# A change to a kernel

A Trainium2 kernel in raw Bass. Each change is traced through the code before it is run; then its result is given, and at the end why.

## The inputs

From the reference program:

~~~python
kernel_name = 'mk_dlrm_tower_d1_rec_r8_07d3df'
~~~

The reference program's inputs, by name, type and shape:

~~~text
dense_ctx: float32 [512, 16]
ids: int32 [512, 27]
tbl_0: float32 [1250, 128]
tbl_1: float32 [125000, 128]
tbl_2: float32 [1000, 128]
tbl_3: float32 [1000, 128]
tbl_4: float32 [12500, 128]
tbl_5: float32 [1250, 128]
tbl_6: float32 [1250, 128]
tbl_7: float32 [1250, 128]
tbl_8: float32 [12500, 128]
tbl_9: float32 [1250, 128]
tbl_10: float32 [1250, 128]
tbl_11: float32 [12500, 128]
tbl_12: float32 [1000, 128]
tbl_13: float32 [1250, 128]
tbl_14: float32 [12500, 128]
tbl_15: float32 [12500, 128]
tbl_16: float32 [1000, 128]
tbl_17: float32 [1000, 128]
tbl_18: float32 [12500, 128]
tbl_19: float32 [1000, 128]
tbl_20: float32 [12500, 128]
tbl_21: float32 [12500, 128]
tbl_22: float32 [1250, 128]
tbl_23: float32 [1250, 128]
tbl_24: float32 [1000, 128]
tbl_25: float32 [1000, 128]
tbl_26: float32 [1250, 128]
W_top1: float32 [367, 512]
b_top1: float32 [512]
W_top2: float32 [512, 256]
b_top2: float32 [256]
W_top3: float32 [256, 1]
~~~

## The kernel

This version passes the check below.

~~~python
import concourse.bass as bass
import concourse.mybir as mybir
from contextlib import ExitStack
F32 = mybir.dt.float32
F32R = mybir.dt.float32r
I32 = mybir.dt.int32
I16 = mybir.dt.int16
ALU = mybir.AluOpType
ACT = mybir.ActivationFunctionType
P = 128
BATCH, D, DENSE = 512, 128, 16
H1, H2 = 512, 256
ROWS = [1250, 125000, 1000, 1000, 12500, 1250, 1250, 1250, 12500, 1250, 1250, 12500, 1000, 1250,
        12500, 12500, 1000, 1000, 12500, 1000, 12500, 12500, 1250, 1250, 1000, 1000, 1250]
NF = len(ROWS)
BLOCKS = BATCH // P
TP = P
NS = 12
SMALL = ([f for f in range(NF) if ROWS[f] == 1000] + [f for f in range(NF) if ROWS[f] == 1250])[:NS]
BIG = [f for f in range(NF) if f not in SMALL]
ORDER = BIG + SMALL[-1:] + SMALL[:-1]
NB = len(BIG)
SLOT = [ORDER.index(f) for f in SMALL]
COLS = [slice(0, BATCH)] * (NS - 1) + [slice(P, BATCH)]
WIDTH = [cols.stop - cols.start for cols in COLS]
CHUNKS = [-(-ROWS[f] // TP) for f in SMALL]
MAXCH = max(CHUNKS)
PIECES = [[(0, 2), (2, 4), (4, CHUNKS[t])] if t == 0 else [(0, CHUNKS[t])] for t in range(NS)]
PIECE0 = [sum(len(p) for p in PIECES[:t]) for t in range(NS)]
RUN = 4
RUNS = [[(r, min(r + RUN, b)) for a, b in PIECES[t] for r in range(a, b, RUN)] for t in range(NS)]
RUNS_DONE = [sum(len(runs) for runs in RUNS[:t + 1]) for t in range(NS)]
RUN_OF = [n for n, run in enumerate(run for t in range(NS) for run in RUNS[t]) for _ in range(*run)]
KINDS = sorted(set(CHUNKS))
DONE = [sum(CHUNKS[:t + 1]) for t in range(NS)]
BYACT = [1, 2] * (NS // 2)
ACT_HOTS = [sum(BYACT[:t]) for t in range(NS)]
DVE_HOTS = [sum(CHUNKS[:t]) - ACT_HOTS[t] for t in range(NS)]
LOWAT = 1
RAWS, SPLITS, HOTS, EBANKS = 4, 3, 16, 3
GROUP = 4
GATHERED = [NB + 1] + [NB] * (BLOCKS - 1)
GROUPS = [[list(range(q, min(q + GROUP, GATHERED[c]))) for q in range(0, GATHERED[c], GROUP)]
          for c in range(BLOCKS)]
NG = len(GROUPS[0])
BEFORE = {2: (0, 0), 3: (0, 1), 5: (0, 2), 6: (0, 3), 8: (1, 0), 9: (1, 1), 10: (1, 2), 11: (1, 3)}
EMB_USES = ([use for t in range(NS) for use in ([BEFORE[t]] if t in BEFORE else []) + [t]]
            + [(2, 0), "z0", "z1", (2, 1), (2, 2), (2, 3), (3, 0), (3, 1), "z2", (3, 2), (3, 3), "z3"])
DVE_COPIES = [(2, NG - 1), (3, NG - 1)]
USE = {what: n for n, what in enumerate(EMB_USES)}
BLOCK_USES = [USE[NS - 2] + 1] + [max(USE[c, NG - 1], USE[NS - 1]) + 1 for c in range(1, BLOCKS)]
ND = NF - 1
FOLDS = ND // 2
NPAIR = FOLDS * NF
ZW = NPAIR + DENSE
KCH = [(k, min(P, ZW - k)) for k in range(0, ZW, P)]
LANES = 32
QUADS = P // LANES
GCOLS = LANES // 2 * ND
def pair_rows():
    rows = []
    for k in range(FOLDS):
        for p in range(NF):
            a, b = (p, k + 1) if p <= k else (NF - 1 - p, NF - 1 - k)
            i, j = sorted((ORDER[a], ORDER[b]))
            rows.append(j * (j - 1) // 2 + i)
    return rows + list(range(NPAIR, ZW))
def build(nc, ids, small_ids, small_tables, tables, dense, w1, b1, w2, b2, w3, out):
    ctx = ExitStack()
    with ctx:
        def sb(name, shape, dt=F32):
            return ctx.enter_context(nc.sbuf_tensor(name, shape, dt))
        def ps(name, shape):
            return ctx.enter_context(nc.psum_tensor(name, shape, F32))
        def sem(name):
            return ctx.enter_context(nc.semaphore(name))
        idx = sb("idx", [P, BLOCKS, NF], I32)
        sids = sb("sids", [TP, RAWS, BATCH], I16)
        raw = sb("raw", [TP, RAWS, MAXCH * D])
        hi = sb("hi", [TP, SPLITS, MAXCH * D], F32R)
        lo = sb("lo", [TP, SPLITS, MAXCH * D], F32R)
        hot = sb("hot", [TP, HOTS, BATCH], F32R)
        square = sb("square", [TP, 2, BATCH])
        negrow = sb("negrow", [TP, len(KINDS), MAXCH])
        rowid = sb("rowid", [TP, len(KINDS), MAXCH])
        ident = sb("ident", [P, P])
        upper = sb("upper", [P, FOLDS, NF])
        got = sb("got", [P, BLOCKS, NB + 1, D])
        et = sb("et", [P, BATCH, NF])
        dots = sb("dots", [P, ND, LANES])
        z = sb("z", [P, BLOCKS, ZW])
        zt = sb("zt", [P, len(KCH), P])
        h1t = sb("h1t", [P, H1 // P, P])
        h2t = sb("h2t", [P, H2 // P, P])
        y = sb("y", [P, BLOCKS])
        w1s = sb("w1s", [P, len(KCH), H1])
        w2s = sb("w2s", [P, H1 // P, H2])
        w3s = sb("w3s", [P, H2 // P])
        b1s = sb("b1s", [P, H1 // P])
        b2s = sb("b2s", [P, H2 // P])
        emb = [ps(f"emb{i}", [P, BATCH]) for i in range(EBANKS)]
        gram = ps("gram", [P, 2, 512])
        hid = [ps(f"hid{i}", [P, 2, 256]) for i in range(2)]
        tail = ps("tail", [P, 512])
        hid2 = [tail[:, 0:P], hid[0][:, 0, P:2 * P]]
        def group_views(c, g):
            slots = GROUPS[c][g]
            return (et[:, c * P:(c + 1) * P, slots[0]:slots[-1] + 1],
                    emb[USE[c, g] % EBANKS][:, 0:len(slots) * P].rearrange("p (q b) -> p b q", b=P))
        def uses_copied(engine, uses):
            by_dve = sum(what in DVE_COPIES for what in EMB_USES[:uses])
            zs = sum(isinstance(what, str) for what in EMB_USES[:uses])
            engine.wait_ge(emb_copied, uses - by_dve - zs)
            if by_dve:
                engine.wait_ge(emb_copied_dve, by_dve)
            if zs:
                engine.wait_ge(zt_copied, 2 * zs)
        def z_lines(c):
            return z[:, c, 0:NPAIR].rearrange("p (k i) -> p k i", i=NF)
        idx_in = sem("idx_in")
        table_in = [sem(f"table_in{n}") for n in range(sum(len(p) for p in PIECES))]
        sids_in = [sem(f"sids_in{t}") for t in range(NS)]
        dense_in = sem("dense_in")
        w1_in, w2_in, vec_in = sem("w1_in"), sem("w2_in"), sem("vec_in")
        filled, consts, rows_made = sem("filled"), sem("consts"), sem("rows_made")
        gram_cleared = sem("gram_cleared")
        hi_made, lo_made = sem("hi_made"), sem("lo_made")
        hot_made, act_hot_made, runs_used = sem("hot_made"), sem("act_hot_made"), sem("runs_used")
        squared, warmed = sem("squared"), sem("warmed")
        emb_full, emb_copied, emb_copied_dve = sem("emb_full"), sem("emb_copied"), sem("emb_copied_dve")
        gathered = [[sem(f"gathered{c}_{g}") for g in range(NG)] for c in range(BLOCKS)]
        gram_full, dots_made = sem("gram_full"), sem("dots_made")
        folded, z_made = sem("folded"), sem("z_made")
        zt_full, zt_copied = sem("zt_full"), sem("zt_copied")
        h1_full, h1_made = sem("h1_full"), sem("h1_made")
        h2_full, h2_made, h2_high_made = sem("h2_full"), sem("h2_made"), sem("h2_high_made")
        y_full, y_copied, y_out = sem("y_full"), sem("y_copied"), sem("y_out")
        block = ctx.enter_context(nc.Block())
        @block.sync
        def _(sp):
            sp.dma_start(idx[:, :, :], ids.rearrange("(p c) f -> p c f", c=BLOCKS)).then_inc(idx_in, 16)
            for t in range(NS):
                if t >= RAWS:
                    sp.wait_ge(runs_used, RUNS_DONE[t - RAWS])
                if t:
                    sp.dma_start(sids[:, t % RAWS, :], small_ids[t, :].partition_broadcast(TP)
                                 ).then_inc(sids_in[t], 16)
                for n, (a, b) in enumerate(PIECES[t]):
                    sp.dma_start(raw[:, t % RAWS, a * D:b * D],
                                 small_tables[t][:, a * D:b * D]
                                 ).then_inc(table_in[PIECE0[t] + n], 16)
                if t == RAWS:
                    sp.dma_start(z[:, :, NPAIR:ZW], dense.rearrange("(p c) d -> p c d", c=BLOCKS)).then_inc(dense_in, 16)
                    sp.dma_start(w1s[:, :, :], w1.rearrange("(n p) m -> p n m", p=P)).then_inc(w1_in, 16)
                    sp.dma_start(w2s[:, :, :], w2.rearrange("(k p) m -> p k m", p=P)).then_inc(w2_in, 16)
                    sp.dma_start(w3s[:, :], w3).then_inc(vec_in, 16)
                    sp.dma_start(b1s[:, :], b1).then_inc(vec_in, 16)
                    sp.dma_start(b2s[:, :], b2).then_inc(vec_in, 16)
            sp.wait_ge(y_copied, BLOCKS)
            sp.dma_start(out.rearrange("(p c) o -> p (c o)", c=BLOCKS), y[:, :]).then_inc(y_out, 16)
            sp.wait_ge(y_out, 16)
        @block.gpsimd
        def _(pool):
            for n, ch in enumerate(KINDS):
                nc.gpsimd.iota(rowid[:, n, 0:ch], pattern=[[1, ch]], base=0, channel_multiplier=ch,
                               allow_small_or_imprecise_dtypes=True).then_inc(rows_made, 1)
                nc.gpsimd.iota(negrow[:, n, 0:ch], pattern=[[-1, ch]], base=0, channel_multiplier=-ch,
                               allow_small_or_imprecise_dtypes=True).then_inc(rows_made, 1)
            nc.gpsimd.memset(ident[:, :], 0.0).then_inc(filled, 1)
            nc.gpsimd.memset(upper[:, :, :], 0.0).then_inc(filled, 1)
            pool.wait_ge(filled, 2)
            nc.gpsimd.affine_select(out=ident[:, :], in_=ident[:, :], compare_op=ALU.not_equal, fill=1.0,
                                    base=0, pattern=[[-1, P]], channel_multiplier=1).then_inc(consts, 1)
            nc.gpsimd.affine_select(out=upper[:, :, :], in_=upper[:, :, :], compare_op=ALU.is_ge, fill=1.0,
                                    base=0, pattern=[[1, FOLDS], [-1, NF]], channel_multiplier=0).then_inc(consts, 1)
            pool.wait_ge(idx_in, 16)
            for c in range(BLOCKS):
                for g, slots in enumerate(GROUPS[c]):
                    for q in slots:
                        pool.indirect_dma_start(got[:, c, q, :], None, tables[ORDER[q]][:, :],
                                                bass.IndirectOffsetOnAxis(idx[:, c, ORDER[q]:ORDER[q] + 1], 0)
                                                ).then_inc(gathered[c][g], 16)
        @block.scalar
        def _(act):
            def split_high(t):
                if t >= SPLITS:
                    act.wait_ge(runs_used, RUNS_DONE[t - SPLITS])
                for n, (a, b) in enumerate(PIECES[t]):
                    act.wait_ge(table_in[PIECE0[t] + n], 16)
                    nc.scalar.activation(hi[:, t % SPLITS, a * D:b * D], raw[:, t % RAWS, a * D:b * D],
                                         ACT.Copy).then_inc(hi_made, 1)
            def copy_small(t):
                act.wait_ge(runs_used, RUNS_DONE[t])
                nc.scalar.activation(et[:, COLS[t], SLOT[t]], emb[USE[t] % EBANKS][:, 0:WIDTH[t]], ACT.Copy).then_inc(emb_copied, 1)
            def copy_group(c, g):
                act.wait_ge(emb_full, c * NG + g + 1)
                nc.scalar.activation(*group_views(c, g), ACT.Copy).then_inc(emb_copied, 1)
            def one_hots(t):
                act.wait_ge(sids_in[t], 16)
                for i in range(BYACT[t]):
                    ch, m = CHUNKS[t] - BYACT[t] + i, ACT_HOTS[t] + i
                    if m == 0:
                        act.wait_ge(warmed, 1)
                    if m >= 2:
                        act.wait_ge(act_hot_made, m - 1)
                    nc.scalar.activation(square[:, m % 2, 0:WIDTH[t]], sids[:, t % RAWS, COLS[t]], ACT.Square,
                                         bias=negrow[:, KINDS.index(CHUNKS[t]), ch:ch + 1]
                                         ).then_inc(squared, 1)
                for i in range(BYACT[t]):
                    n, m = DONE[t] - BYACT[t] + i, ACT_HOTS[t] + i
                    act.wait_ge(squared, m + 1)
                    if n >= HOTS:
                        act.wait_ge(runs_used, RUN_OF[n - HOTS] + 1)
                    nc.scalar.activation(hot[:, n % HOTS, 0:WIDTH[t]], square[:, m % 2, 0:WIDTH[t]], ACT.Relu,
                                         bias=1.0, scale=-1.0).then_inc(act_hot_made, 1)
            def fold_first(c):
                act.wait_ge(dots_made, 2 * c + 1)
                nc.scalar.activation(z_lines(c), dots[:, 0:FOLDS, 0:NF], ACT.Copy).then_inc(folded, 1)
            def relu_1(c, half):
                act.wait_ge(h1_full, 2 * c + half + 1)
                for i in range(2):
                    m = 2 * half + i
                    last = nc.scalar.activation(h1t[:, m, :], hid[half][:, i, 0:P], ACT.Relu,
                                                bias=b1s[:, m:m + 1])
                last.then_inc(h1_made, 1)
            def relu_2(c):
                act.wait_ge(h2_full, 2 * c + 1)
                nc.scalar.activation(h2t[:, 0, :], hid2[0], ACT.Relu, bias=b2s[:, 0:1]).then_inc(h2_made, 1)
            act.dma_start(sids[:, 0, :], small_ids[0, :].partition_broadcast(TP)).then_inc(sids_in[0], 16)
            act.wait_ge(rows_made, 2 * len(KINDS))
            nc.scalar.activation(square[:, 0, 0:1], negrow[:, 0, 0:1], ACT.Square).then_inc(warmed, 1)
            split_high(0)
            one_hots(0)
            for t in range(NS):
                if t + 1 < NS:
                    split_high(t + 1)
                    one_hots(t + 1)
                if t in BEFORE:
                    copy_group(*BEFORE[t])
                copy_small(t)
            act.wait_ge(vec_in, 48)
            copy_group(2, 0)
            fold_first(0)
            relu_1(0, 0)
            fold_first(1)
            relu_1(0, 1)
            relu_2(0)
            copy_group(2, 1)
            relu_1(1, 0)
            copy_group(2, 2)
            relu_1(1, 1)
            relu_2(1)
            fold_first(2)
            copy_group(3, 0)
            copy_group(3, 1)
            relu_1(2, 0)
            copy_group(3, 2)
            relu_1(2, 1)
            relu_2(2)
            fold_first(3)
            relu_1(3, 0)
            relu_1(3, 1)
            relu_2(3)
        @block.vector
        def _(dve):
            nc.vector.memset(gram[:, :, :], 0.0).then_inc(gram_cleared, 1)
            dve.wait_ge(rows_made, 2 * len(KINDS))
            for t in range(NS):
                dve.wait_ge(sids_in[t], 16)
                for ch in range(CHUNKS[t] - BYACT[t]):
                    for n, (a, b) in enumerate(PIECES[t]):
                        if ch == a + LOWAT:
                            dve.wait_ge(hi_made, PIECE0[t] + n + 1)
                            nc.vector.tensor_tensor(
                                lo[:, t % SPLITS, a * D:b * D], raw[:, t % RAWS, a * D:b * D],
                                hi[:, t % SPLITS, a * D:b * D].bitcast(F32), ALU.subtract).then_inc(lo_made, 1)
                    n = DONE[t] - CHUNKS[t] + ch
                    if n >= HOTS:
                        dve.wait_ge(runs_used, RUN_OF[n - HOTS] + 1)
                    nc.vector.tensor_scalar(hot[:, n % HOTS, 0:WIDTH[t]], sids[:, t % RAWS, COLS[t]],
                                            rowid[:, KINDS.index(CHUNKS[t]), ch:ch + 1], None,
                                            ALU.is_equal).then_inc(hot_made, 1)
            def relu_2_high(c):
                dve.wait_ge(h2_full, 2 * c + 2)
                nc.vector.tensor_scalar(h2t[:, 1, :], hid2[1], b2s[:, 1:2], 0.0, ALU.add, ALU.max
                                        ).then_inc(h2_high_made, 1)
            def copy_last_group(c):
                dve.wait_ge(emb_full, (c + 1) * NG)
                nc.vector.tensor_copy(*group_views(c, NG - 1)).then_inc(emb_copied_dve, 1)
            def copy_y(c):
                dve.wait_ge(y_full, c + 1)
                nc.vector.tensor_copy(y[:, c:c + 1], tail[:, H2:H2 + 1]).then_inc(y_copied, 1)
            def make_z(c):
                dve.wait_ge(gram_full, c + 1)
                if c:
                    dve.wait_ge(z_made, c)
                    dve.wait_ge(folded, c)
                for a, b in ((0, FOLDS), (FOLDS, ND)):
                    nc.vector.transpose(
                        dots[:, a:b, :].rearrange("p j (h g) -> p j h g", h=2),
                        gram[:, :, 0:GCOLS].rearrange("p h (g j) -> p j h g", j=ND)[:, a:b]
                    ).then_inc(dots_made, 1)
                dve.wait_ge(dots_made, 2 * c + 2)
                dve.wait_ge(folded, c + 1)
                nc.vector.copy_predicated(z_lines(c), upper[:, :, :].bitcast(I32),
                                          dots[:, ND - 1:FOLDS - 1:-1, NF - 1::-1]).then_inc(z_made, 1)
            def copy_zt(c):
                dve.wait_ge(zt_full, c + 1)
                zbank = emb[USE[f"z{c}"] % EBANKS]
                full = len(KCH) - 1
                nc.vector.tensor_copy(zt[:, 0:full, :].rearrange("p n b -> p (n b)"),
                                      zbank[:, 0:full * P]).then_inc(zt_copied, 1)
                nc.vector.tensor_copy(zt[0:KCH[-1][1], full, :],
                                      zbank[0:KCH[-1][1], full * P:(full + 1) * P]).then_inc(zt_copied, 1)
            dve.wait_ge(consts, 2)
            dve.wait_ge(vec_in, 48)
            make_z(0)
            copy_zt(0)
            make_z(1)
            copy_zt(1)
            relu_2_high(0)
            copy_y(0)
            copy_last_group(2)
            relu_2_high(1)
            make_z(2)
            copy_y(1)
            copy_zt(2)
            copy_last_group(3)
            relu_2_high(2)
            make_z(3)
            copy_y(2)
            copy_zt(3)
            relu_2_high(3)
            copy_y(3)
        @block.tensor
        def _(pe):
            def look_up_run(t, run):
                a, b = RUNS[t][run]
                bank = emb[USE[t] % EBANKS][:, 0:WIDTH[t]]
                piece = [n for n, (first, _) in enumerate(PIECES[t]) if first == a]
                if run == 0 and USE[t] >= EBANKS:
                    uses_copied(pe, USE[t] - EBANKS + 1)
                if piece:
                    pe.wait_ge(hi_made, PIECE0[t] + piece[0] + 1)
                for ch in range(a, b):
                    act_ch = ch - (CHUNKS[t] - BYACT[t])
                    if act_ch < 0:
                        pe.wait_ge(hot_made, DVE_HOTS[t] + ch + 1)
                    else:
                        pe.wait_ge(act_hot_made, ACT_HOTS[t] + act_ch + 1)
                    nc.tensor.matmul(bank, hi[:, t % SPLITS, ch * D:(ch + 1) * D],
                                     hot[:, (DONE[t] - CHUNKS[t] + ch) % HOTS, 0:WIDTH[t]],
                                     start=(ch == 0), stop=False)
                if piece:
                    pe.wait_ge(lo_made, PIECE0[t] + piece[0] + 1)
                for ch in range(a, b):
                    last = nc.tensor.matmul(bank, lo[:, t % SPLITS, ch * D:(ch + 1) * D],
                                            hot[:, (DONE[t] - CHUNKS[t] + ch) % HOTS, 0:WIDTH[t]],
                                            start=False, stop=(ch == CHUNKS[t] - 1))
                last.then_inc(runs_used, 1)
            def transpose_group(c, g):
                n = USE[c, g]
                pe.wait_ge(gathered[c][g], 16 * len(GROUPS[c][g]))
                if n >= EBANKS:
                    uses_copied(pe, n - EBANKS + 1)
                for i, q in enumerate(GROUPS[c][g]):
                    last = nc.tensor.transpose(emb[n % EBANKS][:, i * P:(i + 1) * P], got[:, c, q, :],
                                               ident[:, :])
                last.then_inc(emb_full, 1)
            def some_dots(c, quarter):
                if quarter == 0:
                    uses_copied(pe, BLOCK_USES[c])
                    if c:
                        pe.wait_ge(dots_made, 2 * c)
                for g in range(quarter * LANES // 4, (quarter + 1) * LANES // 4):
                    for s in range(QUADS):
                        b = c * P + s * LANES + g
                        last = nc.tensor.matmul(
                            gram[s * LANES:s * LANES + ND, g // 16, g % 16 * ND:(g % 16 + 1) * ND],
                            et[:, b, 0:ND], et[:, b, 1:NF], start=True, stop=True)
                if quarter == 3:
                    last.then_inc(gram_full, 1)
            def transpose_z(c):
                if c == 0:
                    pe.wait_ge(dense_in, 16)
                pe.wait_ge(z_made, c + 1)
                n = USE[f"z{c}"]
                zbank = emb[n % EBANKS]
                uses_copied(pe, n - EBANKS + 1)
                for n, (k, rows) in enumerate(KCH):
                    last = nc.tensor.transpose(zbank[0:rows, n * P:(n + 1) * P], z[:, c, k:k + rows],
                                               ident[:, :])
                last.then_inc(zt_full, 1)
            def layer_1(c, half):
                if c:
                    pe.wait_ge(h1_made, 2 * (c - 1) + half + 1)
                    if half == 0:
                        pe.wait_ge(h2_high_made, c)
                for i in range(2):
                    m = 2 * half + i
                    for n, (k, rows) in enumerate(KCH):
                        if m == 0 and n != 1:
                            pe.wait_ge(zt_copied, 2 * c + (n > 0) + 1)
                        last = nc.tensor.matmul(hid[half][:, i, 0:P], w1s[0:rows, n, m * P:(m + 1) * P],
                                                zt[0:rows, n, :], start=(n == 0), stop=(n == len(KCH) - 1))
                last.then_inc(h1_full, 1)
            def layer_2(c, half):
                if c and half == 0:
                    pe.wait_ge(y_copied, c)
                pe.wait_ge(h1_made, 2 * c + half + 1)
                for m in range(H2 // P):
                    for k in range(2 * half, 2 * half + 2):
                        last = nc.tensor.matmul(hid2[m], w2s[:, k, m * P:(m + 1) * P], h1t[:, k, :],
                                                start=(k == 0), stop=(k == H1 // P - 1))
                    if half == 1:
                        last.then_inc(h2_full, 1)
            def layer_3(c):
                for k in range(H2 // P):
                    pe.wait_ge((h2_made, h2_high_made)[k], c + 1)
                    last = nc.tensor.matmul(tail[:, H2:H2 + 1], h2t[:, k, :], w3s[:, k:k + 1],
                                            start=(k == 0), stop=(k == H2 // P - 1))
                last.then_inc(y_full, 1)
            pe.wait_ge(consts, 2)
            for t in range(NS - 1):
                if t in BEFORE:
                    transpose_group(*BEFORE[t])
                for run in range(len(RUNS[t])):
                    look_up_run(t, run)
            pe.wait_ge(gram_cleared, 1)
            transpose_group(*BEFORE[NS - 1])
            look_up_run(NS - 1, 0)
            some_dots(0, 0)
            look_up_run(NS - 1, 1)
            some_dots(0, 1)
            look_up_run(NS - 1, 2)
            some_dots(0, 2)
            transpose_group(2, 0)
            some_dots(0, 3)
            pe.wait_ge(w1_in, 16)
            pe.wait_ge(w2_in, 16)
            pe.wait_ge(vec_in, 48)
            some_dots(1, 0)
            some_dots(1, 1)
            transpose_z(0)
            some_dots(1, 2)
            layer_1(0, 0)
            some_dots(1, 3)
            layer_1(0, 1)
            layer_2(0, 0)
            transpose_z(1)
            layer_2(0, 1)
            transpose_group(2, 1)
            layer_1(1, 0)
            layer_3(0)
            transpose_group(2, 2)
            transpose_group(2, 3)
            some_dots(2, 0)
            layer_1(1, 1)
            some_dots(2, 1)
            layer_2(1, 0)
            some_dots(2, 2)
            layer_2(1, 1)
            some_dots(2, 3)
            layer_3(1)
            transpose_group(3, 0)
            transpose_group(3, 1)
            transpose_z(2)
            layer_1(2, 0)
            transpose_group(3, 2)
            layer_1(2, 1)
            transpose_group(3, 3)
            some_dots(3, 0)
            layer_2(2, 0)
            some_dots(3, 1)
            layer_2(2, 1)
            some_dots(3, 2)
            some_dots(3, 3)
            layer_3(2)
            transpose_z(3)
            layer_1(3, 0)
            layer_1(3, 1)
            layer_2(3, 0)
            layer_2(3, 1)
            layer_3(3)
def kernel(**inputs):
    import numpy as np
    import concourse.bacc as bacc
    from concourse.bass_utils import run_bass_kernel_spmd
    def padded(a, rows):
        out = np.zeros((rows,) + a.shape[1:], a.dtype)
        out[:len(a)] = a
        return out
    given = {name: np.asarray(a) for name, a in inputs.items()}
    ids = given["ids"]
    arrays = {
        "ids": ids,
        "small_ids": ids.reshape(P, BLOCKS, NF).transpose(2, 1, 0).reshape(NF, BATCH)[SMALL].astype(np.int16),
        "dense": given["dense_ctx"],
        "w1": padded(given["W_top1"][pair_rows()], len(KCH) * P),
        "b1": given["b_top1"].reshape(H1 // P, P).T,
        "w2": given["W_top2"],
        "b2": given["b_top2"].reshape(H2 // P, P).T,
        "w3": given["W_top3"].reshape(H2 // P, P).T,
    }
    for f in ORDER[:GATHERED[0]]:
        arrays[f"tbl_{f}"] = given[f"tbl_{f}"]
    for t, f in enumerate(SMALL):
        arrays[f"small_{t}"] = padded(given[f"tbl_{f}"], CHUNKS[t] * TP).reshape(TP, CHUNKS[t] * D)
    arrays = {f"in_{k}": np.ascontiguousarray(a) for k, a in arrays.items()}
    nc = bacc.Bacc("TRN2", target_bir_lowering=False, num_devices=1)
    aps = {name[3:]: nc.dram_tensor(name, a.shape, mybir.dt.from_np(a.dtype), kind="ExternalInput").ap()
           for name, a in arrays.items()}
    out = nc.dram_tensor("out_y", (BATCH, 1), F32, kind="ExternalOutput").ap()
    tables = {f: aps.pop(f"tbl_{f}") for f in ORDER[:GATHERED[0]]}
    small_tables = [aps.pop(f"small_{t}") for t in range(NS)]
    build(nc, tables=tables, small_tables=small_tables, out=out, **aps)
    return run_bass_kernel_spmd(nc, [arrays], core_ids=[0]).results[0]["out_y"]
~~~

## The check

Each version is built for the chip and then run in the instruction-level simulator with its race detector on. The run must end, and the outputs must be finite and agree with the reference within bounds. A version can fail by a data race, a semaphore race, a deadlock, NaN or inf, wrong values, a read of memory that it has not written, or a refusal by the build. The simulator fills memory that was never written with NaN and refuses most reads of bytes that still belong to an earlier tile.

## Change 1, to the kernel above

~~~diff
--- before.py
+++ after.py
@@ -21,7 +21,7 @@
 ORDER = BIG + SMALL[-1:] + SMALL[:-1]
 NB = len(BIG)
 SLOT = [ORDER.index(f) for f in SMALL]
-COLS = [slice(0, BATCH)] * (NS - 1) + [slice(P, BATCH)]
+COLS = [slice(0, BATCH)] * (NS - 1) + [slice(2 * P, BATCH)]
 WIDTH = [cols.stop - cols.start for cols in COLS]
 CHUNKS = [-(-ROWS[f] // TP) for f in SMALL]
 MAXCH = max(CHUNKS)
@@ -30,25 +30,29 @@
 RUN = 4
 RUNS = [[(r, min(r + RUN, b)) for a, b in PIECES[t] for r in range(a, b, RUN)] for t in range(NS)]
 RUNS_DONE = [sum(len(runs) for runs in RUNS[:t + 1]) for t in range(NS)]
+HI_OF = [[PIECE0[t] + 1 + [first <= a < end for first, end in PIECES[t]].index(True) for a, _ in RUNS[t]]
+         for t in range(NS)]
 RUN_OF = [n for n, run in enumerate(run for t in range(NS) for run in RUNS[t]) for _ in range(*run)]
 KINDS = sorted(set(CHUNKS))
 DONE = [sum(CHUNKS[:t + 1]) for t in range(NS)]
 BYACT = [1, 2] * (NS // 2)
 ACT_HOTS = [sum(BYACT[:t]) for t in range(NS)]
 DVE_HOTS = [sum(CHUNKS[:t]) - ACT_HOTS[t] for t in range(NS)]
-LOWAT = 1
+LOWAT = [[min(a + (t == 0 or n == 0), CHUNKS[t] - BYACT[t] - 1) for n, (a, _) in enumerate(RUNS[t])]
+         for t in range(NS)]
 RAWS, SPLITS, HOTS, EBANKS = 4, 3, 16, 3
 GROUP = 4
-GATHERED = [NB + 1] + [NB] * (BLOCKS - 1)
+GATHERED = [NB + 1] * 2 + [NB] * 2
 GROUPS = [[list(range(q, min(q + GROUP, GATHERED[c]))) for q in range(0, GATHERED[c], GROUP)]
           for c in range(BLOCKS)]
 NG = len(GROUPS[0])
-BEFORE = {2: (0, 0), 3: (0, 1), 5: (0, 2), 6: (0, 3), 8: (1, 0), 9: (1, 1), 10: (1, 2), 11: (1, 3)}
-EMB_USES = ([use for t in range(NS) for use in ([BEFORE[t]] if t in BEFORE else []) + [t]]
-            + [(2, 0), "z0", "z1", (2, 1), (2, 2), (2, 3), (3, 0), (3, 1), "z2", (3, 2), (3, 3), "z3"])
+BEFORE = {2: (0, 0), 4: (0, 1), 5: (0, 2), 7: (0, 3), 8: (1, 0), 9: (1, 1), 10: (1, 2)}
+LAST = NS - 1
+EMB_USES = ([use for t in range(LAST) for use in ([BEFORE[t]] if t in BEFORE else []) + [t]]
+            + [(1, 3), (2, 0), LAST, (2, 1), "z0", "z1", (2, 2), (2, 3), (3, 0), (3, 1), "z2", (3, 2), (3, 3), "z3"])
 DVE_COPIES = [(2, NG - 1), (3, NG - 1)]
 USE = {what: n for n, what in enumerate(EMB_USES)}
-BLOCK_USES = [USE[NS - 2] + 1] + [max(USE[c, NG - 1], USE[NS - 1]) + 1 for c in range(1, BLOCKS)]
+BLOCK_USES = [USE[LAST - 1] + 1, USE[1, NG - 1] + 1] + [max(USE[c, NG - 1], USE[LAST]) + 1 for c in (2, 3)]
 ND = NF - 1
 FOLDS = ND // 2
 NPAIR = FOLDS * NF
@@ -142,9 +146,7 @@
             for t in range(NS):
                 if t >= RAWS:
                     sp.wait_ge(runs_used, RUNS_DONE[t - RAWS])
-                if t:
-                    sp.dma_start(sids[:, t % RAWS, :], small_ids[t, :].partition_broadcast(TP)
-                                 ).then_inc(sids_in[t], 16)
+                sp.dma_start(sids[:, t % RAWS, :], small_ids[t, :].partition_broadcast(TP)).then_inc(sids_in[t], 16)
                 for n, (a, b) in enumerate(PIECES[t]):
                     sp.dma_start(raw[:, t % RAWS, a * D:b * D],
                                  small_tables[t][:, a * D:b * D]
@@ -226,28 +228,28 @@
             def relu_2(c):
                 act.wait_ge(h2_full, 2 * c + 1)
                 nc.scalar.activation(h2t[:, 0, :], hid2[0], ACT.Relu, bias=b2s[:, 0:1]).then_inc(h2_made, 1)
-            act.dma_start(sids[:, 0, :], small_ids[0, :].partition_broadcast(TP)).then_inc(sids_in[0], 16)
             act.wait_ge(rows_made, 2 * len(KINDS))
             nc.scalar.activation(square[:, 0, 0:1], negrow[:, 0, 0:1], ACT.Square).then_inc(warmed, 1)
             split_high(0)
             one_hots(0)
-            for t in range(NS):
-                if t + 1 < NS:
-                    split_high(t + 1)
-                    one_hots(t + 1)
+            for t in range(LAST):
+                split_high(t + 1)
+                one_hots(t + 1)
                 if t in BEFORE:
                     copy_group(*BEFORE[t])
                 copy_small(t)
             act.wait_ge(vec_in, 48)
+            copy_group(1, 3)
             copy_group(2, 0)
             fold_first(0)
+            copy_small(LAST)
+            copy_group(2, 1)
             relu_1(0, 0)
             fold_first(1)
             relu_1(0, 1)
             relu_2(0)
-            copy_group(2, 1)
+            copy_group(2, 2)
             relu_1(1, 0)
-            copy_group(2, 2)
             relu_1(1, 1)
             relu_2(1)
             fold_first(2)
@@ -268,9 +270,9 @@
             for t in range(NS):
                 dve.wait_ge(sids_in[t], 16)
                 for ch in range(CHUNKS[t] - BYACT[t]):
-                    for n, (a, b) in enumerate(PIECES[t]):
-                        if ch == a + LOWAT:
-                            dve.wait_ge(hi_made, PIECE0[t] + n + 1)
+                    for n, (a, b) in enumerate(RUNS[t]):
+                        if ch == LOWAT[t][n]:
+                            dve.wait_ge(hi_made, HI_OF[t][n])
                             nc.vector.tensor_tensor(
                                 lo[:, t % SPLITS, a * D:b * D], raw[:, t % RAWS, a * D:b * D],
                                 hi[:, t % SPLITS, a * D:b * D].bitcast(F32), ALU.subtract).then_inc(lo_made, 1)
@@ -319,8 +321,8 @@
             make_z(1)
             copy_zt(1)
             relu_2_high(0)
+            copy_last_group(2)
             copy_y(0)
-            copy_last_group(2)
             relu_2_high(1)
             make_z(2)
             copy_y(1)
@@ -337,11 +339,9 @@
             def look_up_run(t, run):
                 a, b = RUNS[t][run]
                 bank = emb[USE[t] % EBANKS][:, 0:WIDTH[t]]
-                piece = [n for n, (first, _) in enumerate(PIECES[t]) if first == a]
                 if run == 0 and USE[t] >= EBANKS:
                     uses_copied(pe, USE[t] - EBANKS + 1)
-                if piece:
-                    pe.wait_ge(hi_made, PIECE0[t] + piece[0] + 1)
+                pe.wait_ge(hi_made, HI_OF[t][run])
                 for ch in range(a, b):
                     act_ch = ch - (CHUNKS[t] - BYACT[t])
                     if act_ch < 0:
@@ -351,8 +351,7 @@
                     nc.tensor.matmul(bank, hi[:, t % SPLITS, ch * D:(ch + 1) * D],
                                      hot[:, (DONE[t] - CHUNKS[t] + ch) % HOTS, 0:WIDTH[t]],
                                      start=(ch == 0), stop=False)
-                if piece:
-                    pe.wait_ge(lo_made, PIECE0[t] + piece[0] + 1)
+                pe.wait_ge(lo_made, RUNS_DONE[t] - len(RUNS[t]) + run + 1)
                 for ch in range(a, b):
                     last = nc.tensor.matmul(bank, lo[:, t % SPLITS, ch * D:(ch + 1) * D],
                                             hot[:, (DONE[t] - CHUNKS[t] + ch) % HOTS, 0:WIDTH[t]],
@@ -421,21 +420,22 @@
                                             start=(k == 0), stop=(k == H2 // P - 1))
                 last.then_inc(y_full, 1)
             pe.wait_ge(consts, 2)
-            for t in range(NS - 1):
+            for t in range(LAST):
                 if t in BEFORE:
                     transpose_group(*BEFORE[t])
                 for run in range(len(RUNS[t])):
                     look_up_run(t, run)
             pe.wait_ge(gram_cleared, 1)
-            transpose_group(*BEFORE[NS - 1])
-            look_up_run(NS - 1, 0)
             some_dots(0, 0)
-            look_up_run(NS - 1, 1)
+            look_up_run(LAST, 0)
             some_dots(0, 1)
-            look_up_run(NS - 1, 2)
+            transpose_group(1, 3)
+            look_up_run(LAST, 1)
             some_dots(0, 2)
             transpose_group(2, 0)
             some_dots(0, 3)
+            look_up_run(LAST, 2)
+            transpose_group(2, 1)
             pe.wait_ge(w1_in, 16)
             pe.wait_ge(w2_in, 16)
             pe.wait_ge(vec_in, 48)
@@ -449,11 +449,10 @@
             layer_2(0, 0)
             transpose_z(1)
             layer_2(0, 1)
-            transpose_group(2, 1)
+            transpose_group(2, 2)
             layer_1(1, 0)
+            transpose_group(2, 3)
             layer_3(0)
-            transpose_group(2, 2)
-            transpose_group(2, 3)
             some_dots(2, 0)
             layer_1(1, 1)
             some_dots(2, 1)
@@ -469,8 +468,8 @@
             transpose_group(3, 2)
             layer_1(2, 1)
             transpose_group(3, 3)
+            layer_2(2, 0)
             some_dots(3, 0)
-            layer_2(2, 0)
             some_dots(3, 1)
             layer_2(2, 1)
             some_dots(3, 2)
~~~

### Trace

1. Hunks in order.
- `COLS` last entry becomes 256:512, so `WIDTH[11]` is 256.
- `HI_OF` is new. `LOWAT` becomes a per-run table. `GATHERED` is [16,16,15,15].
- `BEFORE`, `LAST`, `EMB_USES` and `BLOCK_USES` are rewritten; they fix the emb banks and the `emb_copied` waits.
- SP now loads `sids[0]`; the ACT DMA is gone.
- The ACT tail is reordered: (1,3), (2,0), fold 0, LAST, (2,1), later (2,2).
- DVE makes `lo` per run; `copy_last_group(2)` comes before `copy_y(0)`.
- PE waits `hi_made` and `lo_made` on every run. LAST's runs, the groups, `layer_3(0)` and `layer_2(2,0)` move.

2. Constants. CHUNKS are eight 8s, then four 10s. RUNS lengths are 3, then 2 for t=1..7, then 3 for t=8..11. RUNS_DONE is 3,5,7,9,11,13,15,17,20,23,26,29. NB is 15 and `SLOT[11]` is 15. `PIECE0` is 0, then t+2.

3. Coverage of `et` slot 15. Blocks 0 and 1 get it from groups (0,3) and (1,3), slots 12..15. Blocks 2 and 3 get it from LAST, columns 256:512. The gather loop takes 16 slots for c=1, `got` has NB+1=16 slots, and tables exist for `ORDER[:16]`. Nothing is left unwritten, and `64` is the right `gathered` count for (1,3).

4. `HI_OF` gives 1,2,3 for t=0 and t+3 after. `split_high` increments once per piece, so table t's only piece brings the count to t+3. That matches.

5. Does every `lo` run get made once? The DVE chunk loop has CHUNKS-BYACT trips. t=0: 1,3,5 of 7 trips. t=1: 1,4 of 6. t=8: 1,4,8 of 9. t=9 and t=11: 1,4,min(8,7)=7 of 8. All values are distinct and inside the loop, so `lo_made` rises by one per run in run order. PE waits `RUNS_DONE[t] - len(RUNS[t]) + run + 1`: for t=9, 21,22,23; for LAST 27,28,29. Exact.

6. Is `lo` or `raw` overwritten early? `hi_made` t+3 comes after ACT's wait for `RUNS_DONE[t - SPLITS]`, so the `lo` slot is free. SP reloads `raw` and `sids` after `RUNS_DONE[t - RAWS]`, and each of those runs waited for its `lo` and its hots. `sids[0]` is loaded before anything waits on it.

7. Use numbers: 0:t0, 1:t1, 2:(0,0), 3:t2, 4:t3, 5:(0,1), 6:t4, 7:(0,2), 8:t5, 9:t6, 10:(0,3), 11:t7, 12:(1,0), 13:t8, 14:(1,1), 15:t9, 16:(1,2), 17:t10, 18:(1,3), 19:(2,0), 20:LAST, 21:(2,1), 22:z0, 23:z1, 24:(2,2), 25:(2,3), 26:(3,0), 27:(3,1), 28:z2, 29:(3,2), 30:(3,3), 31:z3. ACT copies in this same order.

8. PE starts LAST (use 20, bank 2) before uses 18 and 19. Does its wait still cover the bank? `uses_copied(18)` covers use 17, the previous holder of bank 2. Then (1,3) in bank 0 waits 16 and (2,0) in bank 1 waits 17. LAST's accumulation stays open across them and across gram matmuls, all in other banks, so no `start` clears its bits; the Trainium skill's PSUM page bounds that clear to one bank.

9. Later waits. (2,1) bank 0 waits 19, which includes (1,3). z0 bank 1 waits 20, including (2,0). z1 bank 2 waits 21, including LAST. (2,2) waits 22. (2,3) bank 1 waits 23: emb 22, zt 2. (3,0): zt 4. (3,1): emb 23. z2: DVE copy 1. (3,2): emb 24. (3,3): 25. z3 waits 29: zt 6. Each covers the bank's previous holder.

10. `BLOCK_USES` is 18,19,26,31. Block 1 needs uses through (1,3) only, since LAST does not write columns 128:256. Block 3 needs emb 26, DVE 2, zt 6; ACT makes 12+14=26 copies. `emb_full` targets 8,9,10 for (1,3),(2,0),(2,1) match PE order.

11. Deadlock in the main loop. ACT iteration 7 makes hots 72 and 73 is its only one for t=8 (BYACT 1: n=73), waiting on chunk 57.
Correction: only 73 is ACT's; chunk 57 is in t7's run 0, needing uses through 8. Iteration 8 waits on chunk 67, t8 run 0, which needs use 10, copied in iteration 7. Iteration 9: chunk 77, t9 run 0, needs use 12, copied in iteration 8. Iteration 10: chunks 86 and 87, t10 run 0 (count 24), needs use 14, copied in iteration 9. The moved groups: (0,1) at t=4 needs use 2; (0,3) at t=7 needs use 7, copied in iteration 5. All progress. DVE's early `lo` at ch 7 waits only on `hi_made`, filled at the start of ACT's previous iteration.

12. Tail. `some_dots(0,0)` needs `copy_small(10)`, the end of ACT's loop. `look_up_run(11,2)` comes before tg(2,1), and tg(2,1) needs only (1,3), which ACT copies before it blocks on `fold_first(0)` or LAST's 29 runs. `fold_first(0)` needs `gram_full` 1, issued earlier. `some_dots(1,0)` needs `dots_made` 2, from DVE `make_z(0)`. `fold_first(1)` follows `relu_1(0,0)`, whose layer is issued before `some_dots(1,3)`. No cycle.

13. DVE waits for emb_full 12 before `copy_y(0)`; PE issues tg(2,3) before `layer_3(0)`, and tg(2,3) needs only zt 2 and emb 22. `layer_1(1,0)` needs `relu_2_high(0)`, still ahead of that copy. `layer_2(1,0)` needs `y_copied` 1, reachable.

14. `layer_2(2,0)` waits `y_copied` 2 and `h1_made` 5. DVE reaches `copy_y(1)` after `make_z(2)`; ACT reaches `relu_1(2,0)` after (3,0) and (3,1). Does its open group in `tail` and `hid[0]` meet another start? Only `some_dots(3,0)` and `(3,1)` lie between it and `layer_2(2,1)`, both in gram. ACT's `copy_group(3,2)` does not wait on layer 2, so `some_dots(3,0)` goes ahead.

15. Forecast. No fault is found. The riskiest new access is LAST's early start in emb bank 2, closed by `uses_copied(pe, USE[t] - EBANKS + 1)` with value 18, and the `lo` at a capped chunk, closed by the distinct in-range `LOWAT` values. The version is expected to pass.

Verdict before the run: it passes the check (chance of passing: 92 in 100).

### Result

The version passed the check. It also gave the right result on a Trainium2 chip.

## Why change 1 passed

A near version read memory that it had not written, or went out of bounds:

~~~text
RuntimeError: Attempt to read data for sbuf tensor lo (id: 10) accessed memory that's uninitialized
~~~

From that version to this one:

~~~diff
--- before.py
+++ after.py
@@ -39,6 +39,6 @@
 ACT_HOTS = [sum(BYACT[:t]) for t in range(NS)]
 DVE_HOTS = [sum(CHUNKS[:t]) - ACT_HOTS[t] for t in range(NS)]
-LOWAT = [[min(a + 1, 4 * n + 1) for n, (a, b) in enumerate(RUNS[t])] if t == 0 else
-         [a if n else 1 for n, (a, b) in enumerate(RUNS[t])] for t in range(NS)]
+LOWAT = [[min(a + (t == 0 or n == 0), CHUNKS[t] - BYACT[t] - 1) for n, (a, _) in enumerate(RUNS[t])]
+         for t in range(NS)]
 RAWS, SPLITS, HOTS, EBANKS = 4, 3, 16, 3
 GROUP = 4
~~~

The riskiest place is where DVE makes `lo`, now once per run. It happens only if `ch == LOWAT[t][n]` falls inside `range(CHUNKS[t] - BYACT[t])`.

For t=9 that loop has 10-2 = 8 trips, ch 0 to 7, and the last run starts at a=8. The near version's `[a if n else 1 ...]` gives 8, so that `lo` is never made. The new `min(..., CHUNKS[t] - BYACT[t] - 1)` caps it at 7. For t=8 the loop has 9 trips and 8 is reached.

In the near version the count did not save the read. PE waits for `lo_made` 23 before t=9's last run, and t=10's first `lo` can supply it. PE then reads chunks 8 and 9 of slot 9 % 3 = 0. The earlier tables in that slot (0, 3, 6) have 8 chunks each, so columns 1024:1280 were never written. The message names `lo` as uninitialized. It does not name the run; t=9 is likely, being the first whose `lo` is skipped.

The rule, from the code, is that each run needs exactly one `lo`, made in run order at a trip inside the loop. Here t=9 and t=11 give 1, 4, 7, and PE's targets 21 to 23 and 27 to 29 count them exactly. `HI_OF` gives t+3 for these tables, so the subtraction waits for the whole table's `hi`.

The trace in hindsight. Step 5 decided it: it ran the capped `LOWAT` values against the trip counts and matched them to `lo_made`. Step 11's "makes hots 72 and 73" is false, since only 73 is made for t=8; the step corrects itself. Step 12's "tg(2,1) needs only (1,3)" omits `gathered[2][1]` at 64. Step 13's "needs only zt 2 and emb 22" omits `gathered[2][3]` at 48 for three slots. Neither omission changes the result, because the gathers wait on nothing later than `idx_in`. The pass settles the cycle questions of steps 11 to 14 for this order, and the separate chip run gave the right result too.

To carry over. When production of a buffer is triggered by an equality test inside a loop, check that each trigger value lies within that loop's trip count for every table (t=8 and t=9 both have 10 chunks but differ in trips), and that a later increment cannot fill the consumer's count in place of a skipped one.
